# A change to a kernel

A Trainium2 kernel in Tile. Each change is traced through the code before it is run; then its result is given, and at the end why.

## The inputs

From the reference program:

~~~python
kernel_name = 'mk_macaron_d1_jaxref_r8_fc1be9'
def setup_inputs(seed: int=0):
    np.random.seed(seed)
    _w = jnp.asarray
    def _L0_attn_setup():
        import jax, jax.numpy as jnp
        import numpy as np
        import math
        D_MODEL = 128
        N_HEADS = 16
        D_HEAD = D_MODEL // N_HEADS
        BLOCK = 256
        ROPE_BASE = 10000.0
        B, N = (2, 256)
        HEAD_TYPES = np.arange(N_HEADS) % 4
        PI_BITS = (HEAD_TYPES >> 1 & 1).astype(np.float32)
        E_BITS = (HEAD_TYPES & 1).astype(np.float32)
        def _rotate(t, cos, sin):
            t1 = t[..., 0::2]
            t2 = t[..., 1::2]
            r1 = t1 * cos - t2 * sin
            r2 = t1 * sin + t2 * cos
            return jnp.stack([r1, r2], axis=-1).reshape(t.shape)
        key = jax.random.key(seed)
        k1, k2, k3 = jax.random.split(key, 3)
        x = jax.random.normal(k1, (B, N, D_MODEL), dtype=jnp.float32)
        w_qkv = jax.random.normal(k2, (D_MODEL, 3 * D_MODEL), dtype=jnp.float32) * D_MODEL ** (-0.5)
        w_o = jax.random.normal(k3, (D_MODEL, D_MODEL), dtype=jnp.float32) * D_MODEL ** (-0.5)
        log_xi = jnp.full((N_HEADS,), math.log(BLOCK / 8.0), dtype=jnp.float32)
        return {'x': x, 'w_qkv': w_qkv, 'w_o': w_o, 'log_xi': log_xi}
    _L0_attn_in = _L0_attn_setup()
    def _L0_ffn_setup():
        import jax, jax.numpy as jnp
        import numpy as np
        D_MODEL = 128
        D_FF = 512
        NUM_EXPERTS = 8
        TOP_K = 2
        BATCH = 4
        SEQ = 256
        key = jax.random.key(seed)
        ks = jax.random.split(key, 8)
        s = 0.02
        x = jax.random.normal(ks[0], (BATCH, SEQ, D_MODEL), dtype=jnp.float32)
        router_w = jax.random.normal(ks[1], (D_MODEL, NUM_EXPERTS), dtype=jnp.float32) * s
        router_b = jnp.zeros((NUM_EXPERTS,), dtype=jnp.float32)
        W1 = jax.random.normal(ks[2], (NUM_EXPERTS, D_MODEL, D_FF), dtype=jnp.float32) * s
        b1 = jnp.zeros((NUM_EXPERTS, D_FF), dtype=jnp.float32)
        W2 = jax.random.normal(ks[3], (NUM_EXPERTS, D_FF, D_MODEL), dtype=jnp.float32) * s
        b2 = jnp.zeros((NUM_EXPERTS, D_MODEL), dtype=jnp.float32)
        return {'x': x, 'router_w': router_w, 'router_b': router_b, 'W1': W1, 'b1': b1, 'W2': W2, 'b2': b2}
    _L0_ffn_in = _L0_ffn_setup()
    _d = {'L0_attn_x': _L0_attn_in['x'], 'L0_attn_w_qkv': _L0_attn_in['w_qkv'], 'L0_attn_w_o': _L0_attn_in['w_o'], 'L0_attn_log_xi': _L0_attn_in['log_xi'], 'L0_ffn_router_w': _L0_ffn_in['router_w'], 'L0_ffn_router_b': _L0_ffn_in['router_b'], 'L0_ffn_W1': _L0_ffn_in['W1'], 'L0_ffn_b1': _L0_ffn_in['b1'], 'L0_ffn_W2': _L0_ffn_in['W2'], 'L0_ffn_b2': _L0_ffn_in['b2']}
    _x0 = _d['L0_attn_x']
    _d['L0_attn_x'] = jax.random.normal(jax.random.fold_in(jax.random.key(seed), 1), (8, 512, 128), dtype=_x0.dtype)
    del _x0
    return _d
~~~

## The kernel

This version passes the check below. Parts that the changes do not touch are left out, as marked.

~~~python
from contextlib import ExitStack, contextmanager
from functools import partial
import concourse.bass as bass
import concourse.tile as tile
from concourse import mybir
from concourse.bass import ts
from concourse.masks import make_causal_mask, make_identity, make_lower_triangular
from concourse._compat import with_exitstack
FP = mybir.dt.float32
BF = mybir.dt.bfloat16
I32 = mybir.dt.int32
AF = mybir.ActivationFunctionType
ALU = mybir.AluOpType
AX = mybir.AxisListType
PSUM = bass.MemoryType.PSUM
SP = mybir.EngineType.SP
P = 128
B, N, D = 8, 512, 128
T = N // P
H, DH = 16, 8
G = H // 4
SLOT = 32
E, FF = 8, 512
C = FF // P
LN_EPS = 1e-5
MASKED = -1e30
COL_POS = 8
COL_MAX = 9
SUM_LIMIT = 2.0**60
W_LIMIT = 1e15
ROOMS = [(2, 384), (3, 512), (3, 512)]
CAP = max(cap for _, cap in ROOMS)
CT = CAP // P
STOP = object()
def common_constants(nc, const, aps, names):
    w = {}
    rw_sb = const.tile([P, E], FP, name=f"rw_{names}")
    nc.scalar.dma_start(rw_sb, aps["router_w"])
    rb_sb = const.tile([P, E], FP, name=f"rb_{names}")
    nc.scalar.dma_start(rb_sb, aps["router_b"].partition_broadcast(P))
    b1_sb = const.tile([E * C, P], FP, name=f"b1_{names}")
    nc.scalar.dma_start(b1_sb, aps["b1"].rearrange("e (c p) -> (e c) p", p=P))
    b2_sb = const.tile([E, D], FP, name=f"b2_{names}")
    nc.scalar.dma_start(b2_sb, aps["b2"])
    w1_sb = const.tile([P, E, FF], FP, name=f"w1_{names}")
    w2_sb = const.tile([P, E, C, D], FP, name=f"w2_{names}")
# ... lines 47 to 49 left out
    wqkv_sb = const.tile([P, 3 * D], FP, name=f"wqkv_{names}")
    nc.scalar.dma_start(wqkv_sb, aps["w_qkv"])
    wo_sb = const.tile([P, D], FP, name=f"wo_{names}")
    nc.scalar.dma_start(wo_sb, aps["w_o"])
    rope_sb = const.tile([P, 2, T, DH], FP, name=f"rope_{names}")
    nc.scalar.dma_start(rope_sb, aps["rope"])
    pos_sb = const.tile([P, T], FP, name=f"pos_{names}")
    nc.scalar.dma_start(pos_sb, aps["pos"])
    xi_sb = const.tile([P, H], FP, name=f"xi_{names}")
    nc.scalar.dma_start(xi_sb, aps["log_xi"].partition_broadcast(P))
    ident = const.tile([P, P], FP, name=f"ident_{names}")
    make_identity(nc, ident)
    sel = const.tile([E, E, P], FP, name=f"sel_{names}")
# ... lines 63 to 65 left out
        pattern=[[-1, E], [0, P]], channel_multiplier=1,
    )
    before = const.tile([P, E, E], FP, name=f"before_{names}")
# ... lines 69 to 71 left out
        pattern=[[1, E], [-1, E]], channel_multiplier=0,
    )
    neg_half = const.tile([P, T], FP, name=f"neg_half_{names}")
    nc.gpsimd.memset(neg_half, -0.5)
    nc.scalar.activation(xi_sb, xi_sb, AF.Exp)
    decay = const.tile([P, H], FP, name=f"decay_{names}")
# ... lines 78 to 85 left out
class General:
    def __init__(self, tc, ctx, aps, names, nb):
        self.tc, self.nc, self.names, self.nb = tc, tc.nc, names, nb
        nc = self.nc
        def pool(name, bufs, **kw):
            return ctx.enter_context(tc.tile_pool(name=f"{name}_{names}", bufs=bufs, **kw))
        self.const = pool("const", 1)
# ... lines 93 to 97 left out
        self.small = pool("small", 2)
# ... lines 99 to 103 left out
        const = self.const
        b1T = const.tile([P, E * C], FP, name=f"b1T_{names}")
        b1_ps = self.ps_t.tile([P, 512], FP, tag="tr", name=f"b1ps_{names}")
# ... lines 107 to 109 left out
        self.causal = const.tile([P, P], FP, name=f"causal_{names}")
        make_causal_mask(nc, self.causal, mask_val=MASKED)
        self.causal_T = const.tile([P, P], FP, name=f"causalT_{names}")
        make_lower_triangular(nc, self.causal_T, val=MASKED, diag=False)
        self.qpads, self.kpads, self.vpads = [], [], []
        for i in range(nb):
            q_ = const.tile([P, T, H, SLOT], FP, name=f"qpad_{i}_{names}")
            k_ = const.tile([P, T, H, SLOT], FP, name=f"kpad_{i}_{names}")
            v_ = const.tile([P, T, H, SLOT], FP, name=f"vpad_{i}_{names}")
# ... lines 119 to 130 left out
    def layernorm_T(self, xt, key):
        nc, small = self.nc, self.small
        stats = small.tile([P, T, 6], FP, tag="stats", name=f"stats_{key}")
        mv = small.tile([P, T, 2], FP, tag="mv", name=f"mv_{key}")
# ... lines 135 to 138 left out
        var = small.tile([P, T], FP, tag="var", name=f"var_{key}")
        nc.vector.tensor_scalar(var, mv[:, :, 1], LN_EPS, None, ALU.add)
        rstd = small.tile([P, T], FP, tag="rstd", name=f"rstd_{key}")
        nc.gpsimd.tensor_tensor(rstd, var, self.neg_half, ALU.pow)
        xn = self.p2.tile([P, T, D], FP, tag="xn", name=f"xn_{key}")
# ... lines 144 to 148 left out
        tp = self.ps_t.tile([P, N], FP, tag="tr", name=f"xnT_ps_{key}")
        for t in range(T):
            nc.tensor.transpose(tp[:, ts(t, P)], xn[:, t, :], self.ident)
        xnT = self.p2.tile([P, N], FP, tag="xnT", name=f"xnT_{key}")
        nc.vector.tensor_copy(xnT, tp)
        return xnT
    def router(self, xnT, key):
        nc, small = self.nc, self.small
        lp = self.ps_t.tile([P, 512], FP, tag="tr", name=f"lg_ps_{key}")
# ... lines 158 to 161 left out
        lg = small.tile([P, T, E], FP, tag="lg", name=f"lg_{key}")
# ... lines 163 to 167 left out
        other = lg.unsqueeze(2).to_broadcast([P, T, E, E])
        gt = small.tile([P, T, E, E], FP, tag="gt", name=f"gt_{key}")
        eq = small.tile([P, T, E, E], FP, tag="eq", name=f"eq_{key}")
# ... lines 171 to 176 left out
        rank = small.tile([P, T, E], FP, tag="rank", name=f"rank_{key}")
        nc.vector.tensor_reduce(rank, gt, AX.X, ALU.add)
        top = small.tile([P, T], FP, tag="top", name=f"top_{key}")
        nc.vector.tensor_reduce(top, lg, AX.X, ALU.max)
        ex = small.tile([P, T, E], FP, tag="ex", name=f"ex_{key}")
# ... lines 182 to 186 left out
        tot = small.tile([P, T], FP, tag="tot", name=f"tot_{key}")
        nc.vector.tensor_reduce(tot, ex, AX.X, ALU.add)
        nc.vector.reciprocal(tot, tot)
        gates = small.tile([P, T, E], FP, tag="gates", name=f"gates_{key}")
# ... lines 191 to 193 left out
        gp = self.ps_t.tile([P, N], FP, tag="tr", name=f"gT_ps_{key}")
        for t in range(T):
            nc.tensor.transpose(gp[:E, ts(t, P)], gates[:, t, :], self.ident)
        gT = self.p2.tile([E, N], FP, tag="gT", name=f"gT_{key}")
        nc.vector.tensor_copy(gT, gp[:E, :])
        return gT
    def ffn(self, xt, dst, key):
# ... lines 201 to 203 left out
        bp = self.ps_t.tile([P, N], FP, tag="tr", name=f"b2_ps_{key}")
        nc.tensor.matmul(bp, self.b2_sb, gT, start=True, stop=True)
        acc = self.p2.tile([P, N], FP, tag="acc", name=f"acc_{key}")
        nc.scalar.copy(acc, bp)
        def up(e):
            h = self.p2.tile([P, C, N], FP, tag="h", name=f"h_{key}_{e}")
            for cc in range(C // 2):
                z = self.ps_big.tile([P, 2, N], FP, tag="big", name=f"z_{key}_{e}_{cc}")
# ... lines 212 to 226 left out
        def down(e, h):
            gbp = self.ps_t.tile([P, N], FP, tag="tr", name=f"gb_ps_{key}_{e}")
            nc.tensor.matmul(gbp, self.sel[:, e, :], gT, start=True, stop=True)
            gb = self.p3.tile([P, N], FP, tag="gb", name=f"gb_{key}_{e}")
            nc.scalar.copy(gb, gbp)
            y = self.ps_y.tile([P, N], FP, tag="y", name=f"y_{key}_{e}")
            for c in range(C):
                nc.tensor.matmul(
                    y, self.w2_sb[:, e, c, :], h[:, c, :], start=(c == 0), stop=(c == C - 1)
                )
            yg = self.p2.tile([P, N], FP, tag="yg", name=f"yg_{key}_{e}")
            nc.vector.tensor_tensor(yg, y, gb, ALU.mult)
            nc.gpsimd.tensor_tensor(acc, acc, yg, ALU.add)
# ... lines 240 to 244 left out
        op = self.ps_t.tile([P, T, D], FP, tag="tr", name=f"accT_ps_{key}")
# ... lines 246 to 248 left out
    def qkv_slots(self, xt, key, i):
# ... lines 250 to 252 left out
        qkv = self.p2.tile([P, T, 3 * D], FP, tag="qkv", name=f"qkv_{key}")
        for t in range(T):
            pp = self.ps_t.tile([P, 512], FP, tag="tr", name=f"qkv_ps_{key}_{t}")
# ... lines 256 to 265 left out
        r = [self.p1.tile(shape, FP, tag=f"r{j}", name=f"r{j}_{key}") for j in range(4)]
# ... lines 267 to 278 left out
    def slots_T(self, pad, g, dst_name, tag, copy):
        tp = self.ps_t.tile([P, N], FP, tag="tr", name=f"{dst_name}_ps")
        for t in range(T):
            self.nc.tensor.transpose(
                tp[:, ts(t, P)],
                pad[:, t, 4 * g : 4 * g + 4, :].rearrange("p h s -> p (h s)"),
                self.ident,
            )
        dst = self.p2.tile([P, N], FP, tag=tag, name=dst_name)
        copy(dst, tp)
        return dst
    def scores_shifted(self, key, g, i, o):
# ... lines 291 to 294 left out
        for qt in range(T):
            n = (qt + 1) * P
            for pr in range(2):
                s = self.ps_big.tile([P, 2, N], FP, tag="big", name=f"s_{key}_{g}_{qt}_{pr}")
# ... lines 299 to 314 left out
        for kt in range(T):
            n = N - kt * P
            for pr in range(2):
                st = self.ps_big.tile(
# ... lines 319 to 330 left out
                ee = self.p3.tile([P, 2, N], FP, tag="ee", name=f"ee_{key}_{g}_{kt}_{pr}")
# ... lines 332 to 339 left out
    def attention(self, xt, dst, key, i):
        nc = self.nc
        self.qkv_slots(xt, key, i)
        o_tok = self.p2.tile([P, T, D], FP, tag="o_tok", name=f"o_tok_{key}")
        for g in range(G):
            o = self.ps_o.tile([P, N], FP, tag="o", name=f"o_{key}_{g}")
            self.scores_shifted(key, g, i, o)
            oT = self.p2.tile([P, N], FP, tag="oT", name=f"oT_{key}_{g}")
            nc.scalar.copy(oT, o)
            op = self.ps_t.tile([P, T, 4, SLOT], FP, tag="tr", name=f"otok_ps_{key}_{g}")
# ... lines 350 to 353 left out
            rec = self.small.tile([P, T, 4], FP, tag="rec", name=f"rec_{key}_{g}")
# ... lines 355 to 359 left out
        tp = self.ps_t.tile([P, N], FP, tag="tr", name=f"aT_ps_{key}")
        for t in range(T):
            nc.tensor.transpose(tp[:, ts(t, P)], o_tok[:, t, :], self.ident)
        aT = self.p2.tile([P, N], FP, tag="oT", name=f"aT_{key}")
        nc.scalar.copy(aT, tp)
        pp = self.ps_t.tile([P, T, D], FP, tag="tr", name=f"proj_ps_{key}")
# ... lines 366 to 370 left out
def general_path(tc, aps):
    with ExitStack() as ctx:
        s = General(tc, ctx, aps, "gen", 1)
        nc = tc.nc
        with tc.For_i(0, B, 1) as b:
            xt = s.xp.tile([P, T, D], FP, tag="x", name="x_gen")
            nc.sync.dma_start(xt, aps["x"][bass.ds(b, 1)].rearrange("o (t p) d -> p (o t) d", p=P))
            x1 = s.xo.tile([P, T, D], FP, tag="x1", name="x1_gen")
            s.ffn(xt, x1, "gf")
            x2 = s.xo.tile([P, T, D], FP, tag="x2", name="x2_gen")
            s.attention(x1, x2, "ga", 0)
            x3 = s.xo.tile([P, T, D], FP, tag="x3", name="x3_gen")
# ... lines 383 to 387 left out
    def __init__(self, seqs, cap, key, xs, ys):
        self.seqs, self.cap, self.key, self.xs, self.ys = seqs, cap, key, xs, ys
        self.ct = cap // P
        self.parts = [(t, min(3 if cap > 4 * P else 4, self.ct - t))
                      for t in range(0, self.ct, 3 if cap > 4 * P else 4)]
        self.pieces = E * (len(self.parts) * (1 + C) + self.ct) + 1
class InTurn:
    def __init__(self, main):
        self.main = main
    def __getattr__(self, name):
        op = getattr(self.main.nc.gpsimd, name)
        def call(*args, **kw):
            ins = op(*args, **kw)
            self.main.in_turn(ins.ins)
            return ins
        return call
class Main:
    def __init__(self, tc, ctx, aps):
        self.tc, self.nc, self.aps = tc, tc.nc, aps
        nc = self.nc
        def pool(name, bufs, **kw):
            return ctx.enter_context(tc.tile_pool(name=name, bufs=bufs, **kw))
        self.const = pool("const", 1)
# ... lines 411 to 413 left out
        self.small = pool("small", 2)
        self.fp = pool("fp", 2)
        self.yp = pool("yp", 6)
        self.evac, self.phase, self.turn = "act", 0, (None, [])
        self.pool = InTurn(self)
        const = self.const
        self.x = [const.tile([P, T, D], FP, name=f"x_{b}") for b in range(B)]
        def load(name, shape, src, engine=nc.sync):
            t = const.tile(shape, FP, name=name)
            engine.dma_start(t, src)
            return t
        self.load_x(0, 1)
        self.rw_sb = load("rw_sb", [P, E], aps["router_w"], nc.scalar)
        self.rb_sb = load("rb_sb", [P, E], aps["router_b"].partition_broadcast(P), nc.scalar)
        zeros = self.zeros = const.tile([P, CT, D], FP, name="zeros")
# ... lines 429 to 435 left out
        self.w1_sb = const.tile([P, E, FF], FP, name="w1_sb")
        self.w2_sb = const.tile([P, E, C, D], FP, name="w2_sb")
        self.b2_sb = const.tile([P, E, D], FP, name="b2_sb")
# ... lines 439 to 453 left out
        self.ident = ident = const.tile([P, P], FP, name="ident")
        make_identity(nc, ident)
        self.before = before = const.tile([P, E, E], FP, name="before")
        nc.gpsimd.memset(before, 1.0)
        nc.gpsimd.affine_select(
            out=before, in_=before, compare_op=ALU.is_gt, fill=0.0, base=0,
            pattern=[[1, E], [-1, E]], channel_multiplier=0,
        )
        self.neg_half = const.tile([P, T], FP, name="neg_half")
        nc.gpsimd.memset(self.neg_half, -0.5)
        self.earlier = const.tile([P, P], BF, name="earlier")
        nc.gpsimd.memset(self.earlier, 1.0)
        nc.gpsimd.affine_select(
            out=self.earlier, in_=self.earlier, compare_op=ALU.is_gt, fill=0.0, base=0,
            pattern=[[1, P]], channel_multiplier=-1,
        )
        self.ones = const.tile([P, P], BF, name="ones")
        nc.gpsimd.memset(self.ones, 1.0)
        self.ones_f = const.tile([P, 1], FP, name="ones_f")
        nc.gpsimd.memset(self.ones_f, 1.0)
        self.number = const.tile([P, E], FP, name="number")
        nc.gpsimd.iota(self.number, [[1, E]], base=0, channel_multiplier=0,
                       allow_small_or_imprecise_dtypes=True)
        self.b1_sb = b1_sb
        self.pos_sb, self.xi_sb = pos_sb, xi_sb
        self.counts = const.tile([1, 6, E], FP, name="counts")
        self.recs = const.tile([P, B, G, T, 4], FP, name="recs")
        self.ops, self.o_tok, self.normal = {}, {}, {}
    @contextmanager
    def banks(self, *pools):
        self.phase += 1
        with ExitStack() as ctx:
            for name, bufs in pools:
                setattr(self, f"ps_{name}", ctx.enter_context(
                    self.tc.tile_pool(name=f"ps_{name}_{self.phase}", bufs=bufs, space=PSUM)
                ))
            yield
    def in_turn(self, ins, scatter=False):
        last, scatters = self.turn
        for before in [last] if scatter else [last, *scatters]:
            if before is not None:
                self.tc.add_manual_dep(
                    ins, before.name,
                    mybir.DependencyInfo(
                        mybir.DependencyClass.NoSync, mybir.DependencyReason.DATA
                    ),
                    reason="order of the program",
                )
        self.turn = (last, [*scatters, ins]) if scatter else (ins, [])
    def bank(self, shape, name):
        return self.ps_m.tile(shape, FP, tag="m", name=name)
    def bias_columns(self):
        nc = self.nc
        self.b1T = self.const.tile([P, E * C], FP, name="b1T")
        b1_ps = self.bank([P, 512], "b1_ps")
        nc.tensor.transpose(b1_ps[:, : E * C], self.b1_sb, self.ident[: E * C, : E * C])
        nc.vector.tensor_copy(self.b1T, b1_ps[:, : E * C])
    def load_x(self, *seqs):
        for b in seqs:
            self.nc.sync.dma_start(self.x[b], self.aps["x"][b].rearrange("(t p) d -> p t d", p=P))
    def clear(self, i):
        cap = ROOMS[i][1]
        self.nc.sync.dma_start(
            self.xs[i][: E * cap, :].rearrange("(p e r) d -> p e r d", p=P, e=E),
            self.zeros[:, : cap // P].unsqueeze(1).to_broadcast([P, E, cap // P, D]),
        )
    def slots(self):
        const = self.const
        self.qpad = const.tile([P, T, H, SLOT], FP, name="qpad")
        self.kpad = const.tile([P, T, H, SLOT], FP, name="kpad")
        self.vpads = [const.tile([P, T, H, SLOT], FP, name=f"vpad_{i}") for i in range(2)]
        for t_ in (self.qpad, self.kpad, *self.vpads):
            self.nc.scalar.copy(
                t_.rearrange("p t h s -> p (t h s)"),
                self.zeros[:, 0, 0:1].to_broadcast([P, T * H * SLOT]),
            )
    def attention_constants(self):
        nc, const = self.nc, self.const
        pos_sb, xi_sb = self.pos_sb, self.xi_sb
        nc.scalar.activation(xi_sb, xi_sb, AF.Exp)
        decay = const.tile([P, H], FP, name="decay")
        nc.vector.reciprocal(decay, xi_sb)
        nc.vector.memset(decay.rearrange("p (a two) -> p a two", two=2)[:, :, 0], 0.0)
        ndp = const.tile([P, T, H], FP, name="ndp")
        for t in range(T):
            nc.vector.tensor_scalar(
                ndp[:, t, :], decay, pos_sb[:, t : t + 1], -1.0, ALU.mult, ALU.mult
            )
        for t in range(T):
            self.pool.tensor_copy(self.qpad[:, t, :, COL_POS], decay)
        self.pool.tensor_copy(self.qpad[:, :, :, COL_MAX], ndp)
        nc.vector.tensor_copy(
            self.kpad[:, :, :, COL_POS], pos_sb.unsqueeze(2).to_broadcast([P, T, H])
        )
        self.pool.memset(self.kpad[:, :, :, COL_MAX], 1.0)
        for v_ in self.vpads:
            self.pool.memset(v_[:, :, :, DH], 1.0)
    def layernorm(self, xt, key):
        nc, small = self.nc, self.small
        stats = small.tile([P, T, 6], FP, tag="stats", name=f"stats_{key}")
        mv = small.tile([P, T, 2], FP, tag="mv", name=f"mv_{key}")
        for t in range(T):
            nc.vector.bn_stats(stats[:, t, :], xt[:, t, :])
        yield
        for t in range(T):
            nc.vector.bn_aggr(mv[:, t, :], stats[:, t, :])
        var = small.tile([P, T], FP, tag="var", name=f"var_{key}")
        nc.vector.tensor_scalar(var, mv[:, :, 1], LN_EPS, None, ALU.add)
        rstd = small.tile([P, T], FP, tag="rstd", name=f"rstd_{key}")
        self.pool.tensor_tensor(rstd, var, self.neg_half, ALU.pow)
        yield
        xn = self.p3.tile([P, T, D], FP, tag="xn", name=f"xn_{key}")
        for t in range(T):
            nc.vector.tensor_scalar(
                xn[:, t, :], xt[:, t, :], mv[:, t, 0:1], rstd[:, t : t + 1],
                ALU.subtract, ALU.mult,
            )
        yield
        return xn
    def normalise(self, b):
        self.normal[b] = yield from self.layernorm(self.x[b], f"n{b}")
    def transposed(self, xn, key, copy):
        nc = self.nc
        tp = self.bank([P, N], f"xnT_ps_{key}")
        for t in range(T):
            nc.tensor.transpose(tp[:, ts(t, P)], xn[:, t, :], self.ident)
        xnT = self.p2.tile([P, N], FP, tag="xnT", name=f"xnT_{key}")
        copy(xnT, tp)
        return xnT
    def open_group(self, seqs, cap, i, key):
        const = self.const
        g = Group(seqs, cap, key, self.xs[i], self.ys[i])
        assert len(seqs) <= ROOMS[i][0] and cap <= ROOMS[i][1]
        g.to = const.tile([P, len(g.seqs), T, 2], I32, name=f"to_{key}")
        g.back = const.tile([P, len(g.seqs), T, 2], I32, name=f"back_{key}")
        g.gates = const.tile([P, len(g.seqs), T, 2], FP, name=f"gates_{key}")
        g.seen = const.tile([P, E], BF, name=f"seen_{key}")
        return g
    def route(self, g, i):
        nc, small, tc = self.nc, self.small, self.tc
        b = g.seqs[i]
        key = f"{g.key}_{b}"
# ... lines 596 to 606 left out
        lg = small.tile([P, T, E], FP, tag="lg", name=f"lg_{key}")
# ... lines 608 to 612 left out
        other = lg.unsqueeze(2).to_broadcast([P, T, E, E])
        gt = small.tile([P, T, E, E], FP, tag="gt", name=f"gt_{key}")
        eq = small.tile([P, T, E, E], FP, tag="eq", name=f"eq_{key}")
# ... lines 616 to 621 left out
        rank = small.tile([P, T, E], FP, tag="rank", name=f"rank_{key}")
        yield
        nc.vector.tensor_reduce(rank, gt, AX.X, ALU.add)
        mask = small.tile([P, T, E], BF, tag="mask", name=f"mask_{key}")
# ... lines 626 to 641 left out
        posb = small.tile([P, T, E], FP, tag="posb", name=f"posb_{key}")
# ... lines 643 to 646 left out
        sm = small.tile([P, T, 2, E], FP, tag="sm", name=f"sm_{key}")
# ... lines 648 to 669 left out
        with nc.allow_low_precision(reason="counts of at most 32, exact in bf16"):
# ... lines 671 to 673 left out
            else:
                more = small.tile([P, E], BF, tag="more", name=f"more_{key}")
# ... lines 676 to 679 left out
        top = small.tile([P, T], FP, tag="top", name=f"top_{key}")
        nc.vector.tensor_reduce(top, lg, AX.X, ALU.max)
        ex = small.tile([P, T, E], FP, tag="ex", name=f"ex_{key}")
# ... lines 683 to 689 left out
        e2 = small.tile([P, T], FP, tag="e2", name=f"e2_{key}")
        nc.vector.tensor_reduce(e2, ex, AX.X, ALU.max)
        tot = small.tile([P, T], FP, tag="tot", name=f"tot_{key}")
# ... lines 693 to 698 left out
    def close_group(self, g, k):
        nc = self.nc
        cp = self.bank([P, 512], f"cnt_ps_{g.key}")
        nc.tensor.matmul(cp[:1, :E], self.ones[:, 0:1], g.seen, start=True, stop=True)
        nc.vector.tensor_scalar(self.counts[:, k], cp[:1, :E], -float(g.cap), None, ALU.add)
    def experts(self, g):
        nc = self.nc
        key = g.key
        def fetch(e):
            xb = self.fp.tile([P, CT, D], FP, tag="xb", name=f"xb_{key}_{e}")
            nc.sync.dma_start(
                xb[:, : g.ct], g.xs[: E * g.cap, :].rearrange("(t p e) d -> e p t d", p=P, e=E)[e]
            )
            return xb
        def up(e, xb):
            xT = self.fp.tile([P, CAP], FP, tag="xT", name=f"xT_{key}_{e}")
            h = self.fp.tile([P, C, CAP], FP, tag="h", name=f"h_{key}_{e}")
            def turn(t0, nt):
                n0, n = t0 * P, nt * P
                tp = self.bank([P, N], f"xbT_ps_{key}_{e}_{t0}")
                for t in range(nt):
                    nc.tensor.transpose(tp[:, ts(t, P)], xb[:, t0 + t, :], self.ident)
                if self.evac == "act":
                    nc.scalar.copy(xT[:, n0 : n0 + n], tp[:, :n])
                else:
                    nc.vector.tensor_copy(xT[:, n0 : n0 + n], tp[:, :n])
# ... lines 725 to 741 left out
        def down(e, h):
            ys = self.fp.tile([P, CT, D], FP, tag="ysb", name=f"ysb_{key}_{e}")
            def out(t):
                y = self.bank([P, D], f"y_{key}_{e}_{t}")
                for c in range(C):
                    nc.tensor.matmul(
                        y, h[:, c, ts(t, P)], self.w2_sb[:, e, c, :],
                        start=(c == 0), stop=(c == C - 1),
                    )
                nc.vector.tensor_tensor(ys[:, t, :], y, self.b2_sb[:, e], ALU.add)
                if t == g.ct - 1:
                    nc.sync.dma_start(
                        g.ys[: E * g.cap, :].rearrange("(t p e) d -> e p t d", p=P, e=E)[e], ys[:, : g.ct]
                    )
            return [partial(out, t) for t in range(g.ct)]
        loaded = [fetch(0), fetch(1)]
        yield
        h, turns, wides = up(0, loaded.pop(0))
        for piece in turns:
            piece()
            yield
        downs = []
        for e in range(E):
            if e + 1 < E:
                h_next, turns, wides_next = up(e + 1, loaded.pop(0))
            else:
                turns = []
            rest = downs[:1] + turns + downs[1:]
            for i, piece in enumerate(wides):
                piece()
                yield
                k = -(-len(rest) // (len(wides) - i)) if rest else 0
                for other in rest[:k]:
                    other()
                    yield
                rest = rest[k:]
            if e + 2 < E:
                loaded.append(fetch(e + 2))
# ... lines 780 to 785 left out
    def combine(self, g, i, dst=None):
        nc = self.nc
        b = g.seqs[i]
        x = self.x[b]
        got = []
        def add():
            t, yts = got.pop(0)
            for r in range(2):
                nc.vector.scalar_tensor_tensor(
                    x[:, t, :], yts[r], g.gates[:, i, t, r : r + 1], x[:, t, :],
                    ALU.mult, ALU.add,
                )
        for t in range(T):
            yts = []
            for r in range(2):
                yt = self.yp.tile([P, D], FP, tag=f"yt{r}", name=f"yt_{g.key}_{b}_{t}_{r}")
                self.pool.indirect_dma_start(
                    out=yt[:, :], out_offset=None, in_=g.ys[:, :],
                    in_offset=bass.IndirectOffsetOnAxis(
                        ap=g.back[:, i, t, r : r + 1], axis=0
                    ),
                )
                yts.append(yt)
            got.append((t, yts))
            if len(got) > 2:
                add()
            yield
        while got:
            add()
            if dst is not None and not got:
                nc.sync.dma_start(dst[b].rearrange("(t p) d -> p t d", p=P), x)
            yield
    def project(self, b):
        nc = self.nc
        vpad = self.vpads[b % 2]
        key = f"a{b}"
        xn = yield from self.layernorm(self.x[b], key)
        xnT = self.transposed(xn, key, nc.vector.tensor_copy)
        yield
        qkv = self.p1.tile([P, T, 3 * D], FP, tag="qkv", name=f"qkv_{key}")
        for t in range(T):
            pp = self.bank([P, 512], f"qkv_ps_{key}_{t}")
            nc.tensor.matmul(
                pp[:, : 3 * D], xnT[:, ts(t, P)], self.wqkv_sb, start=True, stop=True
            )
            nc.scalar.copy(qkv[:, t, :], pp[:, : 3 * D])
            if t % 2:
                yield
        half = qkv[:, :, : 2 * D].rearrange("p t (a f) -> p t a f", f=32)
        t1 = half[:, :, :, 16:32:2]
        t2 = half[:, :, :, 17:32:2]
        shape = [P, T, 2 * G, DH]
        cos = self.rope_sb[:, 0].unsqueeze(2).to_broadcast(shape)
        sin = self.rope_sb[:, 1].unsqueeze(2).to_broadcast(shape)
        r = [self.p1.tile(shape, FP, tag=f"r{j}", name=f"r{j}_{key}") for j in range(4)]
        self.pool.tensor_tensor(r[0], t1, cos, ALU.mult)
        self.pool.tensor_tensor(r[1], t2, sin, ALU.mult)
        self.pool.tensor_tensor(r[2], t1, sin, ALU.mult)
        yield
        self.pool.tensor_tensor(r[3], t2, cos, ALU.mult)
        self.pool.tensor_tensor(t1, r[0], r[1], ALU.subtract)
        self.pool.tensor_tensor(t2, r[2], r[3], ALU.add)
        heads = qkv.rearrange("p t (s h d) -> p t s h d", s=3, d=DH)
        nc.vector.tensor_copy(vpad[:, :, :, :DH], heads[:, :, 2])
        yield
        nc.vector.tensor_scalar(
            self.qpad[:, :, :, :DH], heads[:, :, 0], float(DH) ** -0.5, None, ALU.mult
        )
        nc.vector.tensor_copy(self.kpad[:, :, :, :DH], heads[:, :, 1])
        yield
    def operands(self, b, g):
        for pad, name, copy in (
            (self.qpad, "qT", self.nc.vector.tensor_copy), (self.kpad, "kT", self.nc.scalar.copy)
        ):
            tp = self.bank([P, N], f"{name}_ps_{b}_{g}")
            for t in range(T):
                self.nc.tensor.transpose(
                    tp[:, ts(t, P)],
                    pad[:, t, 4 * g : 4 * g + 4, :].rearrange("p h s -> p (h s)"),
                    self.ident,
                )
            dst = self.p2.tile([P, N], FP, tag=name, name=f"{name}_{b}_{g}")
            copy(dst, tp)
            self.ops[b, g, name] = dst
            yield
    STEPS = [[(0, 0)], [(1, 0)], [(2, 0), (3, 256)]]
    def scores(self, b, g, s):
        nc = self.nc
        qT, kT = self.ops[b, g, "qT"], self.ops[b, g, "kT"]
        parts = self.STEPS[s]
        width = max(c0 + N - kt * P for kt, c0 in parts)
        st = self.ps_st.tile([P, 4, N], FP, tag="st", name=f"st_{b}_{g}_{s}")
        for kt, c0 in parts:
            for h in range(4):
                r0 = h * SLOT
                nc.tensor.matmul(
                    st[:, h, c0 : c0 + N - kt * P], kT[r0 : r0 + SLOT, ts(kt, P)],
                    qT[r0 : r0 + SLOT, kt * P :], start=True, stop=True,
                )
        ee = self.p2.tile([P, 4, N], FP, tag="ee", name=f"ee_{b}_{g}_{s}")
        for pr in range(2):
            two = slice(2 * pr, 2 * pr + 2)
            nc.scalar.activation(ee[:, two, :width], st[:, two, :width], AF.Exp)
        d = ee.rearrange("p h (a c) -> p h a c", c=256)[:, :, : len(parts), :P]
        self.pool.affine_select(
            out=d, in_=d, compare_op=ALU.is_ge, fill=0.0, base=0,
            pattern=[[0, 4], [0, len(parts)], [1, P]], channel_multiplier=-1,
        )
        return ee
    def values(self, b, g, s, ee):
        if s == 0:
            self.o = self.ps_o.tile([P, N], FP, tag="o", name=f"o_{b}_{g}")
        for kt, c0 in self.STEPS[s]:
            n = N - kt * P
            for h in range(4):
                self.nc.tensor.matmul(
                    self.o[h * SLOT : (h + 1) * SLOT, kt * P :],
                    self.vpads[b % 2][:, kt, 4 * g + h, :], ee[:, h, c0 : c0 + n],
                    start=(kt == 0), stop=(kt == T - 1),
                )
        if s < len(self.STEPS) - 1:
            return None
        oT = self.p2.tile([P, N], FP, tag="oT", name=f"oT_{b}_{g}")
        self.nc.scalar.copy(oT, self.o)
        return oT
    def outputs(self, b, g, oT):
        nc = self.nc
        if g == 0:
            self.o_tok[b] = self.p2.tile([P, T, D], FP, tag="o_tok", name=f"o_tok_{b}")
        op = self.bank([P, T, 4, SLOT], f"otok_ps_{b}_{g}")
        for t in range(T):
            nc.tensor.transpose(
                op[:, t].rearrange("p h s -> p (h s)"), oT[:, ts(t, P)], self.ident
            )
        rec = self.recs[:, b, g]
        nc.vector.reciprocal(rec, op[:, :, :, DH])
        nc.vector.tensor_tensor(
            self.o_tok[b][:, :, ts(g, 32)].rearrange("p t (h d) -> p t h d", d=DH),
            op[:, :, :, :DH], rec.unsqueeze(3).to_broadcast([P, T, 4, DH]), ALU.mult,
        )
    def finish(self, b):
        nc = self.nc
        tp = self.bank([P, N], f"aT_ps_{b}")
        for t in range(T):
            nc.tensor.transpose(tp[:, ts(t, P)], self.o_tok[b][:, t, :], self.ident)
        aT = self.p2.tile([P, N], FP, tag="oT", name=f"aT_{b}")
        nc.scalar.copy(aT, tp)
        yield
        pp = self.bank([P, T, D], f"proj_ps_{b}")
        for t in range(T):
            nc.tensor.matmul(
                pp[:, t, :], aT[:, ts(t, P)], self.wo_sb, start=True, stop=True
            )
        nc.vector.tensor_tensor(self.x[b], pp, self.x[b], ALU.add)
        yield
    def verdict(self, bad):
        nc = self.nc
        nr = B * G * T * 4
        flat = self.recs.rearrange("p b g t h -> p (b g t h)")
        spare = self.p1.tile([P, T * 3 * D], FP, tag="qkv", name="spare")
        okay, wok = spare[:, : nr + 3 * D], spare[:, nr + 3 * D : nr + 6 * D]
        nc.vector.tensor_scalar(okay[:, :nr], flat, 1.0 / SUM_LIMIT, None, ALU.is_ge)
        nc.vector.scalar_tensor_tensor(
            okay[:, :nr], flat, SUM_LIMIT, okay[:, :nr], ALU.is_le, ALU.mult
        )
        nc.vector.tensor_scalar(wok, self.wqkv_sb, -W_LIMIT, None, ALU.is_ge)
        nc.vector.scalar_tensor_tensor(
            okay[:, nr:], self.wqkv_sb, W_LIMIT, wok, ALU.is_le, ALU.mult
        )
        cnt = self.const.tile([P, 1], FP, name="okay_cnt")
        nc.vector.tensor_reduce(cnt, okay, AX.X, ALU.add)
        cp = self.bank([P, 512], "okay_ps")
        nc.tensor.matmul(cp[:1, :1], cnt, self.ones_f, start=True, stop=True)
        over = self.const.tile([1, 1], FP, name="over")
        nc.vector.tensor_reduce(
            over, self.counts.rearrange("o k e -> o (k e)"), AX.X, ALU.max
        )
        nc.vector.tensor_scalar(over, over, 0.5, None, ALU.is_gt)
        nc.vector.scalar_tensor_tensor(
            bad, cp[:1, :1], float(P * (nr + 3 * D)) - 0.5, over, ALU.is_lt, ALU.max
        )
# ... lines 967 to 983 left out
):
# ... lines 985 to 989 left out
    flags = ctx.enter_context(tc.tile_pool(name="flags", bufs=1))
    bad = flags.tile([1, 1], I32, name="bad")
    def run(*streams):
        for s in streams:
            for _ in s:
                pass
    def weave(*streams):
        steps = sorted(
            (a + (b - a) * (j + 0.5) / n, k)
            for k, (_, n, a, b) in enumerate(streams) for j in range(n)
        )
        for _, k in steps:
            next(streams[k][0], None)
        run(*(st[0] for st in streams))
    def take(stream, n):
        for _ in range(n):
            if next(stream, STOP) is STOP:
                return
            yield
    def chain(*streams):
        for s in streams:
            yield from s
    with ExitStack() as main:
# ... lines 1013 to 1017 left out
        f0 = m.open_group([0, 1], 384, 0, "f0")
        f1 = m.open_group([2, 3, 4], 512, 1, "f1")
        f2 = m.open_group([5, 6, 7], 512, 2, "f2")
        g0 = m.open_group([0, 1, 2], 512, 1, "g0")
        g1 = m.open_group([3, 4, 5], 512, 2, "g1")
        g2 = m.open_group([6, 7], 384, 0, "g2")
        order = [f0, f1, f2, g0, g1, g2]
        place = {True: {}, False: {}}
# ... lines 1026 to 1028 left out
        def close(g):
            m.close_group(g, order.index(g))
            yield
        def routes(g, first=0):
            for i in range(first, len(g.seqs)):
                yield from m.route(g, i)
            yield from close(g)
        def opened(g):
            pieces = m.experts(g)
            next(pieces)
            return pieces
        def results(g):
            for i in range(len(g.seqs)):
                yield from m.combine(g, i, out)
        R = 11
        with m.banks(("m", 8)):
            n = [m.normalise(b) for b in range(5)]
            r = [m.route(f0, 0), m.route(f0, 1)]
            def step(*streams):
                for st in streams:
                    next(st, None)
            step(n[0], n[0], n[1], n[1], n[0], n[0])
            step(r[0], n[1], n[1], r[0], r[1], r[0], r[0], r[0], r[1], r[0], r[1], r[1], r[0])
            step(n[2], n[2], n[3], n[3], r[0], r[1], r[1], n[2], n[2], n[3], n[3], r[1], r[1])
            step(n[4], n[4])
            run(r[0], r[1], n[2], n[3], n[4], close(f0))
            m.bias_columns()
            fill = opened(f0)
            m.attention_constants()
            m.load_x(5, 6, 7)
            m.clear(2)
            weave((fill, f0.pieces, 0, 1), (routes(f1), 3 * 8 + 1, 0, 0.6))
            fill, left = opened(f1), f1.pieces
            early = 32
            ready = chain(m.combine(f0, 0), m.project(0), m.operands(0, 0))
            weave(
                (take(fill, early), early, 0, 1), (ready, 17, 0.1, 1),
                (m.combine(f0, 1), 6, 0.4, 0.8), (m.route(f2, 0), R, 0, 1),
            )
            left -= early
        units = [(b, g, s) for b in range(B) for g in range(G) for s in range(len(m.STEPS))]
        per = len(m.STEPS)
        seq = G * per
        due = {}
        def at(u, stream, steps, each=1):
            for k in range(0, steps, each):
                due.setdefault(u + k // each, []).append((stream, min(each, steps - k)))
        for b in range(B):
            u = b * seq
            if b > 1:
                at(u - 16, m.combine(*place[True][b]), 6)
            if b > 0:
                at(u - (9 if b == 1 else 10), m.project(b), 9)
            for g in range(G):
                v = u + g * per
                if g == 0 and b > 0:
                    at(v - 1, m.operands(b, g), 2, 2)
                elif g > 0:
                    at(v - 2, m.operands(b, g), 2)
            at(u + seq + 2, m.finish(b), 2)
            at(u + seq + 4, m.route(*place[False][b]), R)
        at(0, routes(f2, 1), 2 * R + 1)
        at(80, results(g0), 18)
        ends = len(units) + 17
        plan = [(f1, -1, 0, 8), (f2, 23, 25, 44), (g0, 51, 53, 78), (g1, 87, 89, ends)]
        with m.banks(("st", 1), ("o", 1), ("m", 3)):
            held = oT = None
            for n in range(ends):
                quota = 0
                for g, fetch, start, end in plan:
                    if n == fetch:
                        if g.key[0] == "g":
                            run(close(g))
                        ahead = opened(g)
                    if n == start and n > 0:
                        fill, left = ahead, g.pieces
                    if n == end:
# ... lines 1106 to 1114 left out
                last, oT = oT, None
                if held is not None:
                    got = m.values(*held)
                    if got is not None:
                        oT = (*held[:2], got)
                held = (*units[n], ee) if n < len(units) else None
                m.evac = "dve" if n < len(units) else "act"
                work = due.pop(n, [])
                run(take(fill, 1 if quota else 0))
                m.evac = "act"
                if last is not None:
                    m.outputs(*last)
                todo = max(quota - 1, 0)
                for k, (stream, steps) in enumerate(work):
                    some = todo // (len(work) - k + 1)
                    run(take(stream, steps))
                    run(take(fill, some))
                    todo -= some
                run(take(fill, todo))
            run(fill)
            assert not due, due
        with m.banks(("m", 8)):
            rest = results(g1)
            weave((take(ahead, 40), 40, 0, 1), (take(rest, 9), 9, 0.2, 1))
            m.verdict(bad)
            weave((ahead, g2.pieces - 40, 0, 1), (rest, 9, 0, 1))
            run(results(g2))
    flag = nc.values_load(
        bad[0:1, 0:1], min_val=0, max_val=1,
# ... lines 1144 to 1147 left out
_INS = [
# ... lines 1149 to 1151 left out
def _shape_constants():
    import numpy as np
    p = np.arange(N, dtype=np.float32)
    inv_freq = np.float32(10000.0) ** (-(np.arange(0, DH, 2, dtype=np.float32) / DH))
    theta = (p[:, None] * inv_freq[None, :].astype(np.float32)).astype(np.float64)
    table = np.stack([np.cos(theta), np.sin(theta)])
    table = np.concatenate([table, table], axis=-1).reshape(2, T, P, DH)
    rope = np.ascontiguousarray(table.transpose(2, 0, 1, 3)).astype(np.float32)
    return rope, np.ascontiguousarray(p.reshape(T, P).T)
def kernel(**inputs):
# ... lines 1162 to 1171 left out
    for name, a in given:
        arrays[f"in_{name}_dram"] = a
        args.append(
            nc.dram_tensor(
# ... lines 1176 to 1178 left out
    args.append(nc.dram_tensor("out_0_dram", (B, N, D), FP, kind="ExternalOutput").ap())
# ... lines 1180 to 1184 left out
~~~

## The check

Each version is built for the chip and then run in the instruction-level simulator with its race detector on. The run must end, and the outputs must be finite and agree with the reference within bounds. A version can fail by a data race, a semaphore race, a deadlock, NaN or inf, wrong values, a read of memory that it has not written, or a refusal by the build. The simulator fills memory that was never written with NaN and refuses most reads of bytes that still belong to an earlier tile. Tile gives a tile its slot at its first write; tiles of one tag take their slots in the order in which the code first writes them, while other ready work may be reordered; a deadlock over slots is found when the kernel is built.

## Change 1, to the kernel above

~~~diff
--- before.py
+++ after.py
@@ -28,6 +28,7 @@
 COL_MAX = 9
 SUM_LIMIT = 2.0**60
 W_LIMIT = 1e15
+LARGEST = 3.4e38
 ROOMS = [(2, 384), (3, 512), (3, 512)]
 CAP = max(cap for _, cap in ROOMS)
 CT = CAP // P
@@ -413,7 +414,7 @@
         self.p3 = pool("p3", 6)
         self.small = pool("small", 2)
         self.fp = pool("fp", 2)
-        self.yp = pool("yp", 6)
+        self.yp = pool("yp", 8)
         self.evac, self.phase, self.turn = "act", 0, (None, [])
         self.pool = InTurn(self)
         const = self.const
@@ -467,6 +468,12 @@
             out=self.earlier, in_=self.earlier, compare_op=ALU.is_gt, fill=0.0, base=0,
             pattern=[[1, P]], channel_multiplier=-1,
         )
+        self.keep = const.tile([P, P], FP, name="keep")
+        nc.gpsimd.memset(self.keep, LARGEST)
+        nc.gpsimd.affine_select(
+            out=self.keep, in_=self.keep, compare_op=ALU.is_ge, fill=0.0, base=0,
+            pattern=[[1, P]], channel_multiplier=-1,
+        )
         self.ones = const.tile([P, P], BF, name="ones")
         nc.gpsimd.memset(self.ones, 1.0)
         self.ones_f = const.tile([P, 1], FP, name="ones_f")
@@ -705,7 +712,7 @@
         nc = self.nc
         key = g.key
         def fetch(e):
-            xb = self.fp.tile([P, CT, D], FP, tag="xb", name=f"xb_{key}_{e}")
+            xb = self.fp.tile([P, CT, D], FP, tag="xb", bufs=4, name=f"xb_{key}_{e}")
             nc.sync.dma_start(
                 xb[:, : g.ct], g.xs[: E * g.cap, :].rearrange("(t p e) d -> e p t d", p=P, e=E)[e]
             )
@@ -760,6 +767,7 @@
         for piece in turns:
             piece()
             yield
+        loaded.append(fetch(2))
         downs = []
         for e in range(E):
             if e + 1 < E:
@@ -767,16 +775,17 @@
             else:
                 turns = []
             rest = downs[:1] + turns + downs[1:]
+            last = turns[-1] if turns else None
             for i, piece in enumerate(wides):
                 piece()
                 yield
                 k = -(-len(rest) // (len(wides) - i)) if rest else 0
                 for other in rest[:k]:
                     other()
+                    if other is last and e + 3 < E:
+                        loaded.append(fetch(e + 3))
                     yield
                 rest = rest[k:]
-            if e + 2 < E:
-                loaded.append(fetch(e + 2))
             downs = down(e, h)
             if e + 1 < E:
                 h, wides = h_next, wides_next
@@ -807,7 +816,7 @@
                 )
                 yts.append(yt)
             got.append((t, yts))
-            if len(got) > 2:
+            if len(got) > 3:
                 add()
             yield
         while got:
@@ -886,12 +895,14 @@
         for pr in range(2):
             two = slice(2 * pr, 2 * pr + 2)
             nc.scalar.activation(ee[:, two, :width], st[:, two, :width], AF.Exp)
-        d = ee.rearrange("p h (a c) -> p h a c", c=256)[:, :, : len(parts), :P]
-        self.pool.affine_select(
-            out=d, in_=d, compare_op=ALU.is_ge, fill=0.0, base=0,
-            pattern=[[0, 4], [0, len(parts)], [1, P]], channel_multiplier=-1,
-        )
         return ee
+    def causal(self, s, ee, pr):
+        parts = self.STEPS[s]
+        d = ee.rearrange("p h (a c) -> p h a c", c=256)[:, 2 * pr : 2 * pr + 2, : len(parts), :P]
+        self.nc.vector.tensor_tensor(
+            d, d,
+            self.keep.unsqueeze(1).unsqueeze(1).to_broadcast([P, 2, len(parts), P]), ALU.min,
+        )
     def values(self, b, g, s, ee):
         if s == 0:
             self.o = self.ps_o.tile([P, N], FP, tag="o", name=f"o_{b}_{g}")
@@ -1049,21 +1060,24 @@
                     next(st, None)
             step(n[0], n[0], n[1], n[1], n[0], n[0])
             step(r[0], n[1], n[1], r[0], r[1], r[0], r[0], r[0], r[1], r[0], r[1], r[1], r[0])
-            step(n[2], n[2], n[3], n[3], r[0], r[1], r[1], n[2], n[2], n[3], n[3], r[1], r[1])
-            step(n[4], n[4])
+            step(n[2], n[2], n[3], n[3], n[4], n[4])
+            step(r[0], r[1], r[1], n[2], n[2], n[3], n[3], r[1], r[1], n[4], n[4])
             run(r[0], r[1], n[2], n[3], n[4], close(f0))
             m.bias_columns()
             fill = opened(f0)
             m.attention_constants()
             m.load_x(5, 6, 7)
             m.clear(2)
-            weave((fill, f0.pieces, 0, 1), (routes(f1), 3 * 8 + 1, 0, 0.6))
+            weave(
+                (fill, f0.pieces, 0, 1),
+                (chain(routes(f1), m.route(f2, 0)), 3 * 8 + 1 + R, 0, 0.8),
+            )
             fill, left = opened(f1), f1.pieces
-            early = 32
+            early = 34
             ready = chain(m.combine(f0, 0), m.project(0), m.operands(0, 0))
             weave(
-                (take(fill, early), early, 0, 1), (ready, 17, 0.1, 1),
-                (m.combine(f0, 1), 6, 0.4, 0.8), (m.route(f2, 0), R, 0, 1),
+                (take(fill, early), early, 0, 1), (ready, 18, 0, 1),
+                (m.combine(f0, 1), 7, 0.3, 0.6), (m.route(f2, 1), R, 0, 0.9),
             )
             left -= early
         units = [(b, g, s) for b in range(B) for g in range(G) for s in range(len(m.STEPS))]
@@ -1076,7 +1090,7 @@
         for b in range(B):
             u = b * seq
             if b > 1:
-                at(u - 16, m.combine(*place[True][b]), 6)
+                at(u - (14 if b == 2 else 17), m.combine(*place[True][b]), 7, 2 if b == 2 else 1)
             if b > 0:
                 at(u - (9 if b == 1 else 10), m.project(b), 9)
             for g in range(G):
@@ -1086,11 +1100,11 @@
                 elif g > 0:
                     at(v - 2, m.operands(b, g), 2)
             at(u + seq + 2, m.finish(b), 2)
-            at(u + seq + 4, m.route(*place[False][b]), R)
-        at(0, routes(f2, 1), 2 * R + 1)
-        at(80, results(g0), 18)
-        ends = len(units) + 17
-        plan = [(f1, -1, 0, 8), (f2, 23, 25, 44), (g0, 51, 53, 78), (g1, 87, 89, ends)]
+            at(u + seq + 4, m.route(*place[False][b]), R, 2)
+        at(0, routes(f2, 2), R + 1, 2)
+        at(83, results(g0), 21)
+        ends = len(units) + 12
+        plan = [(f1, -1, 0, 9), (f2, 7, 9, 42), (g0, 46, 48, 82), (g1, 82, 84, ends)]
         with m.banks(("st", 1), ("o", 1), ("m", 3)):
             held = oT = None
             for n in range(ends):
@@ -1122,8 +1136,12 @@
                 work = due.pop(n, [])
                 run(take(fill, 1 if quota else 0))
                 m.evac = "act"
+                if n < len(units):
+                    m.causal(units[n][2], ee, 0)
                 if last is not None:
                     m.outputs(*last)
+                if n < len(units):
+                    m.causal(units[n][2], ee, 1)
                 todo = max(quota - 1, 0)
                 for k, (stream, steps) in enumerate(work):
                     some = todo // (len(work) - k + 1)
@@ -1135,9 +1153,9 @@
             assert not due, due
         with m.banks(("m", 8)):
             rest = results(g1)
-            weave((take(ahead, 40), 40, 0, 1), (take(rest, 9), 9, 0.2, 1))
+            weave((take(ahead, 32), 32, 0, 1), (take(rest, 10), 10, 0, 1))
             m.verdict(bad)
-            weave((ahead, g2.pieces - 40, 0, 1), (rest, 9, 0, 1))
+            weave((ahead, g2.pieces - 32, 0, 1), (rest, 11, 0, 1))
             run(results(g2))
     flag = nc.values_load(
         bad[0:1, 0:1], min_val=0, max_val=1,
~~~

### Trace

1. The diff in order.
 - `LARGEST = 3.4e38`: a constant.
 - `yp` goes from 6 to 8 buffers: tags `yt0` and `yt1`.
 - `self.keep`: a new [128,128] fp32 constant written by GpSimd.
 - `xb`: `bufs=4` on its tag.
 - `experts`: `fetch(2)` after the first turns, then `fetch(e + 3)` after the last turn; the old `fetch(e + 2)` is removed.
 - `combine`: the threshold goes from 2 to 3.
 - `scores`: loses its GpSimd `affine_select`; a new `causal` does a VectorE `min` in two halves.
 - Preamble: `n[4]` starts earlier, `route(f2, 0)` and `route(f2, 1)` move forward, step counts change.
 - Main loop: new times for combine, route, `results(g0)`, `plan` and `ends`; two `causal` calls.
 - Tail: weave counts 32, 10 and 11.

2. Space. Added: `keep` 512 B, two more `xb` at 2048 B = 4096 B, two more of each `yt` at 512 B = 2048 B; 6656 B in all. Large printed items in KiB: `x` 16, `w1` 16, `w2` 16, `b2` 4, pads 32, `qkv` and `r` 10, `xn` 12, `fp` 28, `yp` 6. The pool depths of `p1` and `p2` are on left-out lines, so no exact total can be formed. Taking depths 1 and 2 gives roughly 195 KiB before and 201 after, against about 208 usable. The estimate leaves room.

3. Do the fetches cover every expert, in order? `loaded=[0,1]`; `up(0)` pops 0; `fetch(2)` gives [1,2]. At e=0, `up(1)` pops 1, and its last turn appends 3: [2,3]. At e=4, `up(5)` pops 5 and 7 is appended: [6,7]. At e=5 and e=6, 6 and 7 are popped and 8 fails `e + 3 < E`. All eight arrive, each once.

4. Can four `xb` slots deadlock? `fetch(e+3)` needs the slot of expert e-1, whose transposes stand earlier in the code. Across groups: f1 has 73 pieces, 34 taken early. Its nexts run 1 turn, 5 for e=0, then 9 each, so 34 lies about at e=4 and `fetch(7)` comes soon after. `opened(f2)` at n=7 comes well past that (about 30 more pieces by then), so its two tiles reuse slots already read. The SP queue holds no fetch behind a later need.

5. Three layernorms now overlap: n2, n3 and n4 each take two steps before n2 takes its third. `mv` and `rstd` have `small` depth 2. `mv_n4`'s first write needs `mv_n2` released, and that release is n2's `xn` write, which stands later in the code. Is this a cycle? n2's `xn` needs `mv_n2`, `rstd_n2` and a `p3` slot; depth is 6 and only three `xn` exist by then. `rstd_n2` precedes `rstd_n4` in the GpSimd turn order, so n2's `rstd` does not wait on n4's. Slots go at first write, and ready work may move past the blocked `bn_aggr`: n2's `xn` runs, the slot frees, n4 goes on. No cycle.

6. `keep`: pattern `[[1, P]]` with multiplier -1 gives col - p; `is_ge` leaves 3.4e38 where col >= p and 0 below. The old mask tested the same expression on each diagonal block. Exponentials are nonnegative, so `min` gives the value or 0, an infinity becoming 0 or 3.4e38. 3.4e38 is below the fp32 maximum. The row-sum test still sees anything above 2^60.

7. Regions of `causal`. Step 0: width 512, one part, columns 0..127 of heads 0-1, then 2-3. Step 2: parts at 0 and 256, width 256+128=384; blocks 0..127 and 256..383. Both lie inside what `activation` wrote, so no unwritten byte is read. Both inputs and the output are SBUF fp32 from partition 0, with three free dims [2, parts, 128], as the [T,E,E]-like operands elsewhere have; the broadcast has step 0. The Trainium skill gives tensor-tensor three 3-D patterns and warns about inputs in different quadrants; here all start in quadrant 0. The in-place write has the same pattern as its input.

8. Does every reader of `ee` come after both halves? In trip n the scores are made (the call is on a left-out line), `held` takes `ee`, then both `causal` calls are traced. `values(*held)` belongs to trip n+1. Tile orders the VectorE write after both activations and before the matmuls by data. The removed `affine_select` took its GpSimd turn edges along; those were NoSync order only and protected no bytes.

9. Counts in `combine`: four pairs of gathers, one add at t=3, three adds in the `while`: 7 yields, all work before the yield. So 7+9+2=18, `results(g0)` 3*7=21, and 10+11=21 for g1. At most four tiles per tag per stream and two woven streams: 8 slots suffice.

10. Dates, with 12 units per sequence.
 - f1 ends at 9; combine of b=2 takes two steps a unit at 10..13 and its project starts at 14. b=3: 19..25, project 26. f2 ends at 42; b=5: 43..49, project 50.
 - `route(f2, 2)` and its close run 0..5; f2 is fetched at 7, and `seen` gets f2's routes in order 0, 1, 2.
 - g0's route of b=2 runs 40..45, close at 46. g1's b=5: 76..81, close at 82. b=7: finish at 98 and 99, route 100..105, inside `ends`=108.
 - `results(g0)`: 83..103, after g0's end at 82. Equal times 9 (f1 end, f2 start) and 82 (g0 end, g1 fetch) meet in plan order, the earlier group first.

11. Shared rooms. Room 1: g0's first route starts at 16, after f1's last fetch; g0 writes `ys` from 48 after f1's combines end at 37. Room 2: g1's first route starts at 52, after f2's end at 42; g1 writes `ys` from 84 after b=7's combine, 67..73. No result is overwritten before its read. Where g2 is opened, and what happens at `n == end`, is on left-out lines.

12. PSUM: st 4 banks, o 1, m 3 are unchanged. The assertion on `due` holds, as the latest key is 105. g2 has 8*(5+3)+1=65 pieces, split 32 and 33.

13. Weighing: no fault was followed to a failure. The riskiest new access is the in-place `min` on `ee`, closed by `held` being consumed only a trip later; next is `mv` with three layernorms, closed by n2's independent `xn` write. What remains is the unseen opening of g2 and the unsummed space. The forecast is a pass.

Verdict before the run: it passes the check (chance of passing: 86 in 100).

### Result

The version deadlocked.

~~~text
DeadlockException: Deadlock detected!
Tile mv_n4_380 (needed by I-385, InstBNStatsAggregate from kernel.py::566) is waiting for a slot of tag 'mv' of pool 'small' (bufs=2); all of that tag's slots are held by mv_n2_352, mv_n3_366.
If the tiles on a line above must be live at the same time, raise bufs= for their tag or give some of them another tag.
  line 1198, in kernel: with _tile.TileContext(nc) as tc:
~~~

## Trying a fix

The build stops at `mv_n4`: tag 'mv' of `small` has bufs=2, and `mv_n2` and `mv_n3` hold both slots. In `layernorm` the second `next` first writes `mv` and `rstd`; the third reads both for `xn`. The new line `step(n[2], n[2], n[3], n[3], n[4], n[4])` traces three second steps before any third, where the old order kept two alive. Step 5 saw the overlap but trusted reordering to run n2's `xn` ahead of the blocked `bn_aggr`; the build shows that this did not happen. This repair supplies three slots for `mv`, and for `rstd`, whose span is the same. `stats` and `var` are last read before the next stream's second write. More depth keeps the early start of `n[4]`, which the old order of the steps would undo.

~~~diff
--- before.py
+++ after.py
@@ -559,5 +559,5 @@
         nc, small = self.nc, self.small
         stats = small.tile([P, T, 6], FP, tag="stats", name=f"stats_{key}")
-        mv = small.tile([P, T, 2], FP, tag="mv", name=f"mv_{key}")
+        mv = small.tile([P, T, 2], FP, tag="mv", bufs=3, name=f"mv_{key}")
         for t in range(T):
             nc.vector.bn_stats(stats[:, t, :], xt[:, t, :])
@@ -567,5 +567,5 @@
         var = small.tile([P, T], FP, tag="var", name=f"var_{key}")
         nc.vector.tensor_scalar(var, mv[:, :, 1], LN_EPS, None, ALU.add)
-        rstd = small.tile([P, T], FP, tag="rstd", name=f"rstd_{key}")
+        rstd = small.tile([P, T], FP, tag="rstd", bufs=3, name=f"rstd_{key}")
         self.pool.tensor_tensor(rstd, var, self.neg_half, ALU.pow)
         yield
~~~

With three slots each, `mv_n4` and `rstd_n4` can be written while n2 and n3 still hold theirs, and no printed order has four layernorms between those steps. The cost is one 32-byte and one 16-byte tile per partition, before padding. The remaining risk is a second fault hidden behind this deadlock: another tag in the retimed main loop. A pass is more likely than not. Chance of passing: 77 in 100.

The patched version passed the check.

The run confirms that three slots for `mv` and `rstd` let the build finish and the check pass; the patched version was not run on a chip. It cures the fault, keeps the early start of `n[4]`, and gives up a few bytes of SBUF. The `rstd` hunk is not proven, as no run tested it alone: no message named that tag. The printed lines show no further place to mend.

## Why change 1 failed

When all of that tag's slots are held, a write that takes a slot waits for the release of an earlier tile of its tag. When that release hangs on a reader traced after the waiting write, the build completes only if it schedules the later reader first, which `manual_schedule` rules out here: both are on VectorE, which it keeps in the written order. The message names the waiting write and the holders; it does not say why n2's `xn` could not go ahead.

The shortage, three live `mv` tiles for two slots, comes from `small = pool("small", 2)`, the split of `layernorm` at its `yield` lines and the new order of the `step(...)` calls. In the passing kernel n[4] began only after n[2] and n[3] had taken their `xn` steps, so two slots sufficed.

On a chip. The build stops while the instructions are being ordered, so no program exists and nothing reaches a chip.

The trace in hindsight. Step 5 went wrong. It asked "Is this a cycle?" and closed it with "ready work may move past the blocked `bn_aggr`". That permission to reorder does not hold on VectorE here, where `manual_schedule` keeps the written order, so a release written later could not be scheduled first. Independence of n2's `xn` from n4 was argued; that the build would reach it was not.

Step 13 repeated the false closing in "closed by n2's independent `xn` write". Setting the slot depth beside the code order of the `step(...)` lines, with VectorE kept to that order, would have settled it. The patched version makes that count come out even.

To carry over. When a change interleaves generator streams that share a tag, count in code order the tiles written but not yet read for the last time; if the count exceeds the tag's slots, do not rely on reordering to bring a later-written release forward.
